# A change to a kernel

A Trainium2 kernel in raw Bass. Each change is traced through the code before it is run; then its result is given, and at the end why.

## The inputs

From the reference program:

~~~python
kernel_name = 'mk_flamingo_gated_d1_seqx_r8_20ba4e'
~~~

The reference program's inputs, by name, type and shape:

~~~text
x: float32 [1, 1024, 128]
ctx_768: float32 [1, 6404, 96]
g_xattn: float32 [1]
g_ffn: float32 [1]
L0_xattn_Wq: float32 [128, 128]
L0_xattn_bq: float32 [128]
L0_xattn_Wk: float32 [96, 128]
L0_xattn_bk: float32 [128]
L0_xattn_Wv: float32 [96, 128]
L0_xattn_bv: float32 [128]
L0_ffn_W1: float32 [8, 128, 512]
L0_ffn_b1: float32 [8, 512]
L0_ffn_W2: float32 [8, 512, 128]
L0_ffn_b2: float32 [8, 128]
L0_ffn_Wr: float32 [128, 8]
L0_ffn_br: float32 [8]
~~~

## The kernel

This version passes the check below. Parts that the changes do not touch are left out, as marked.

~~~python
import itertools
from contextlib import ExitStack
import concourse.bass as bass
from concourse import mybir
F32 = mybir.dt.float32
F32R = mybir.dt.float32r
I32 = mybir.dt.int32
U32 = mybir.dt.uint32
ALU = mybir.AluOpType
ACT = mybir.ActivationFunctionType
AX = mybir.AxisListType
P = 128
BANK = 512
BLOCK_TILES = [2, 3, 3]
NB = len(BLOCK_TILES)
FIRST_TILE = [sum(BLOCK_TILES[:b]) for b in range(NB)]
# ... lines 17 to 21 left out
H_RING = 4
W_RING = 2
WARM_UP = 10
WARM_FOLD = 4
# ... lines 26 to 44 stand in the diff
SECOND_ROW_UNIT = 11
TURNED_BY_VECTOR = 9
GATHER_UNIT = 19
def load_columns(nc, engine, row, last):
    return list(nc.values_load_multi_w_load_instructions(
        row, engines=[engine], min_val=0, max_val=last,
        skip_runtime_bounds_check_because="the row is a count of experts held to E - 1, times a constant")[1])
def attention_experts(nc, x, ctx, g_xattn, g_ffn, wq, bq, wk, bk, wv, bv, w1, b1, w2, b2, wr, br, out):
    _, NTOK, D = x.shape
    _, NKEY, C = ctx.shape
    HID = wq.shape[1]
    E, _, H = w1.shape
    NT = NTOK // P
    FULL = NKEY // P
    TAIL = NKEY - FULL * P
    NC = FULL + 1
    CA = C + 1
    NG = -(-NC // NATURAL_GROUP)
    NW = -(-NC // WINDOW)
    UNITS = -(-NC // 2)
# ... lines 65 to 67 left out
    PLACED_LAST = NB - 2
    SLOT_TILES = (TOP * PLACED * P + E * (P - 1)) // P
    LOADS = -(-SLOT_TILES // LOAD_GROUP) * LOAD_GROUP
    SPAN_TILES = BLOCK_TILES[-1]
    SPAN = SPAN_TILES * P
    SCALE = float(HID) ** -0.5
    MAXN = max(BLOCK_TILES) * P
    assert D == P and HID == P and H == HC * P and sum(BLOCK_TILES) == NT and TAIL > 0 and C == 96 and SPAN <= BANK
    assert NB == 3 and E * P <= 3 * SPAN
    xv = x.rearrange("a (p t) d -> p (a t) d", t=NT)
    outv = out.rearrange("a (p t) d -> p (a t) d", t=NT)
# ... lines 79 to 83 left out
    def unit_chunks(i):
        return range(2 * i, min(2 * i + 2, NC))
    NMAX = -(-NKEY // BANK)
    assert NMAX == NW and WINDOW * P == BANK and NB == 3
    STAGE_KEY = 2 * STAGE_UNITS * P
# ... lines 89 to 95 stand in the diff
    SLOTS = [(r, t, key, min(PASS[r], ROUND_KEYS[r][1] - key), ROUND_AT[r] + w)
             for r in range(ROUNDS) for w, key in enumerate(range(*ROUND_KEYS[r], PASS[r])) for t in range(BLOCK_TILES[ROUND_BLOCK[r]])]
# ... lines 98 to 110 stand in the diff
        last_chunk = ((e + 1) * H - 1) // C
        return last_chunk // 2
    with ExitStack() as stack:
        def sb(name, shape, dt=F32):
            return stack.enter_context(nc.sbuf_tensor(name, shape, dt))
        def sem(name):
            return stack.enter_context(nc.semaphore(name))
        raw = sb("raw", [P, NC, C])
        ctx_both = sb("ctx_both", [P, 2, NC * CA], F32R)
        ctx_hi, ctx_lo = ctx_both[:, 0, :], ctx_both[:, 1, 0:NC * C]
# ... lines 121 to 123 left out
        cl = ctx_lo.rearrange("p (j c) -> p j c", c=C)
        w1_hi = ctxT_hi[:, 0:E * H]
        w1_lo = ctxT_lo[:, 0:E * H]
# ... lines 127 to 133 left out
        def weights_slot(e):
            r = e % W_SLOTS
            return w_raw[:, r, :, :] if r < W_RING else raw_slots[:, r - W_RING, :, :]
# ... lines 137 to 156 left out
        tok = sb("tok", [P, NT, D])
        norm = sb("norm", [P, NT, D])
        stats = sb("stats", [P, 2, NT, 6])
        mv = sb("mv", [P, 2, NT, 2])
        veps = sb("veps", [P, 2, NT])
        rstd = sb("rstd", [P, 2, NT])
        lean = sb("lean", [P, NT])
# ... lines 164 to 182 left out
        cmp_eq = sb("cmp_eq", [P, 3, E, E])
        rank = sb("rank", [P, NT, E])
# ... lines 185 to 234 left out
        gain = sb("gain", [P, TOP, PLACED])
        r_dram = nc.dram_tensor("routing", [E, SPAN], F32).ap()
# ... lines 237 to 243 stand in the diff
        small_in, x_in, w_consts_in = sem("small_in"), sem("x_in"), sem("w_consts_in")
        x_later_in = sem("x_later_in")
# ... lines 246 to 251 left out
        rows_turned, rows_copied, psum_ones = sem("rows_turned"), sem("rows_copied"), sem("psum_ones")
        fold_made, fold_copied = sem("fold_made"), sem("fold_copied")
        var_ready, rstd_ready, norm_ready, first_norm = sem("var_ready"), sem("rstd_ready"), sem("norm_ready"), sem("first_norm")
# ... lines 255 to 265 left out
        w1_hi_ready, w2_hi_ready, w_lo_ready = sem("w1_hi_ready"), sem("w2_hi_ready"), sem("w_lo_ready")
# ... lines 267 to 274 left out
        lean_ready, w1_lo_split, w2_lo_split = sem("lean_ready"), sem("w1_lo_split"), sem("w2_lo_split")
# ... lines 276 to 281 left out
        def width(b):
            return BLOCK_TILES[b] * P
        def tiles(b):
# ... lines 285 to 301 stand in the diff
                engine.wait_ge(pool_lo_ready, u - POOL_LO.start + 1)
            else:
                engine.wait_ge(lo_ready, u + 1 - (len(POOL_LO) if u >= UNITS else 0))
        def ex_whole(u, js, n):
            return shared[:, E * P + (u % P_RING) * 2 * P * BLOCK_TILES[0]:][:, 0:len(js) * n].rearrange("p (k n) -> p k n", n=n)
        def x_home(b):
            return [UB[0], ps[:, TURNED_BY_VECTOR % 4, :], UB[1]][b]
        def flat(pair):
            return pair.rearrange("p k n -> p (k n)")
        assert max(POST_FIRST.values()) < UNITS and max(POST_PLACED.values()) < UNITS and max(POST_LAST.values()) < SLOT_TILES
        LAST_TILES = slice(FIRST_TILE[-1], NT)
        END_PARTS = [range(0, SPAN_TILES - 1), range(SPAN_TILES - 1, SPAN_TILES)]
        def last_tiles(part):
            return slice(FIRST_TILE[-1] + END_PARTS[part][0], FIRST_TILE[-1] + END_PARTS[part][-1] + 1)
        def end_columns(part):
            return slice(END_PARTS[part][0] * P, (END_PARTS[part][-1] + 1) * P)
# ... lines 318 to 328 stand in the diff
        NB1 = BLOCK_TILES[PLACED_LAST]
        CHOICE = ps[:, 4, :]
        bounds = list(itertools.accumulate([NB1 * E, NB1 * E * E, NB1 * E, NB1, PLACED, E, PLACED * E, TOP * PLACED, E], initial=0))
        lg_p = CHOICE[:, bounds[0]:bounds[1]].rearrange("p (t e) -> p t e", e=E)
        cmp_p = CHOICE[:, bounds[1]:bounds[2]].rearrange("p (t e f) -> p t e f", e=E, f=E)
# ... lines 334 to 340 left out
        assert bounds[9] <= BANK
# ... lines 342 to 347 left out
        HID_AT = [2 * H, 2 * H + SPAN, 2 * H + 2 * SPAN, H]
        assert H_RING == 4 and SPAN <= H and 2 * H + 3 * SPAN <= P_RING * 2 * MAXN
        def hid(buf, u):
            at = HID_AT[u % H_RING]
            return buf[:, :, :].rearrange("p r n -> p (r n)")[:, at:at + SPAN]
        assert NB * UNITS % 2 == 0
        block = stack.enter_context(nc.Block())
        @block.sync
        def _(sync):
            sync.dma_start(tok[:, tiles(0), :], xv[:, tiles(0), :]).then_inc(x_in, 16)
            sync.dma_start(wk_sb[0:C, :], wk).then_inc(small_in, 16)
            sync.dma_start(wk_sb[C:CA, :], bk.rearrange("(a h) -> a h", a=1)).then_inc(small_in, 16)
            for g in range(NG):
                js = group_chunks(g)
                whole = min(js[-1] + 1, FULL)
                sync.dma_start(raw[:, js[0]:whole, :], ctxv[:, js[0]:whole, :]).then_inc(ctx_in[g], 16)
                if g == 0:
                    later = slice(BLOCK_TILES[0], NT)
                    sync.dma_start(tok[:, later, :], xv[:, later, :]).then_inc(x_later_in, 16)
            sync.wait_ge(pad_zeroed, 1)
            sync.dma_start(raw[0:TAIL, FULL, :], ctx[0, FULL * P:NKEY, :]).then_inc(ctx_in[NG - 1], 16)
            sync.dma_start(wv_sb[0:C, 0:HID], wv).then_inc(w_consts_in, 16)
            sync.dma_start(wv_sb[C:CA, 0:HID], bv.rearrange("(a h) -> a h", a=1)).then_inc(w_consts_in, 16)
# ... lines 371 to 382 left out
            for e in range(E):
                if e == W_RING:
                    sync.wait_ge(ctx_lo_ready, NG)
                if e >= W_SLOTS:
                    sync.wait_ge(w_lo_ready, e - W_SLOTS + 1)
                slot, landed = weights_slot(e), w_in[e % W_SLOTS]
                sync.dma_start(slot[:, 0, :], w1[e]).then_inc(landed, 16)
                sync.dma_start(slot[:, 1, :].rearrange("p (c d) -> p c d", d=D),
# ... lines 391 to 401 stand in the diff
            def fetch_routing(e):
                if e == 0:
# ... lines 404 to 432 left out
        def _(pool):
# ... lines 434 to 443 left out
            def inverse_deviation(k):
                which, b = k // NB, k % NB
                pool.wait_ge(var_ready, k + 1)
                nc.gpsimd.tensor_tensor(rstd[:, which, tiles(b)], veps[:, which, tiles(b)],
                                        minus_half[:, tiles(b)], ALU.pow).then_inc(rstd_ready, 1)
            def normalize(k):
# ... lines 450 to 454 left out
                last.then_inc(norm_ready, 1)
# ... lines 456 to 462 left out
            nc.gpsimd.memset(ch[0:TAIL, FULL, C:CA].bitcast(F32), 1.0).then_inc(ones_ready, 1)
# ... lines 464 to 466 left out
            def split_ctxT(w):
                js = window_chunks(w)
                n = len(js) * P
                keys = slice(js[0] * P, js[0] * P + n)
                pool.wait_ge(ctxT_f_ready, w + 1)
                nc.gpsimd.tensor_tensor(ctxT_lo[0:C, keys], ctxT_f[w % len(ctxT_f)][0:C, 0:n],
                                        ctxT_hi[0:C, keys].bitcast(F32), ALU.subtract).then_inc(ctxT_lo_ready, 1)
            def split_ctx(g):
                js = group_chunks(g)
                hi = ch[:, js[0]:js[-1] + 1, 0:C]
                pool.wait_ge(ctx_in[g], 16 if js[-1] < FULL else 32)
                nc.gpsimd.tensor_copy(hi, raw[:, js[0]:js[-1] + 1, :]).then_inc(ctx_hi_ready, 1)
                pool.wait_ge(ctx_hi_ready, g + 1)
                nc.gpsimd.tensor_tensor(cl[:, js[0]:js[-1] + 1, :], raw[:, js[0]:js[-1] + 1, :],
# ... lines 481 to 490 stand in the diff
            for w in range(7, TURNED_BY_VECTOR):
                split_ctxT(w)
            for g in range(3, NG):
                split_ctx(g)
            for u in POOL_LO:
                js = unit_chunks(u)
                n = width(0)
                pool.wait_ge(ex_ready, u + 1)
                pool.wait_ge(ex_used, u - P_RING + 1)
                nc.gpsimd.tensor_tensor(ex_pair(ex_lo, u % P_RING, js, n), ex_whole(u, js, n),
                                        ex_pair(ex_hi, u % P_RING, js, n).bitcast(F32), ALU.subtract).then_inc(pool_lo_ready, 1)
            pool.wait_ge(ctx_lo_ready, NG)
            step(nc.gpsimd.memset(wv_sb[:, HID:HID + 1], 0.0))
            nc.gpsimd.memset(wv_sb[C:CA, HID:HID + 1], 1.0).then_inc(column_ready, 1)
# ... lines 505 to 522 left out
            inverse_deviation(NB)
            normalize(NB)
# ... lines 525 to 532 stand in the diff
                                        w2_hi[:, e, :, :].rearrange("p c d -> p (c d)").bitcast(F32),
                                        ALU.subtract).then_inc(w_lo_ready, 1)
            def place_rows(t):
                for k in range(TOP):
# ... lines 537 to 550 stand in the diff
                if j % LOAD_GROUP == 0:
                    columns[:] = load_columns(nc, mybir.EngineType.Pool, column_of[0:1, 1, j:j + LOAD_GROUP], (E - 1) * P)
                at = columns[j % LOAD_GROUP]
                pool.wait_ge(ys_copied, j + 1)
                half = ys[:, j % Y_RING, 0, :]
# ... lines 556 to 564 stand in the diff
                pool.wait_ge(ys_stored[r], 16 * len(range(r, SLOT_TILES, Y_RING)))
            for t in range(PLACED):
# ... lines 567 to 576 left out
        @block.scalar
        def _(act):
# ... lines 579 to 585 left out
            nc.scalar.activation(bias_col[:, :], UB[1][0:CA, 2 * CA + P:2 * CA + P + 1], ACT.Copy,
                                 scale=SCALE).then_inc(fold_copied, 1)
            def copy_ctxT_hi(w):
                js = window_chunks(w)
# ... lines 590 to 592 left out
                if w == 0:
                    act.wait_ge(psum_ones, 1)
                nc.scalar.copy(ctxT_hi[0:rows_, js[0] * P:js[0] * P + n],
                               window_bank(w)[0:rows_, 0:n]).then_inc(ctxT_hi_ready, 1)
            def copy_ctxT_whole(w):
                n = len(window_chunks(w)) * P
                nc.scalar.copy(ctxT_f[w][0:C, 0:n], window_bank(w)[0:C, 0:n]).then_inc(ctxT_f_ready, 1)
            def copy_x(b):
                act.wait_ge(x_turned, b + 1)
                nc.scalar.copy(xT[:, span(b)], x_home(b)[:, 0:width(b)]).then_inc(x_copied, 1)
            def copy_qk(b):
# ... lines 604 to 606 left out
                nc.scalar.activation(q_hi[:, span(b)], UB[1][0:CA, 0:width(b)], ACT.Identity,
                                     bias=bias_col[:, :]).then_inc(q_hi_ready, 1)
# ... lines 609 to 624 left out
            def beside_first_block(i):
# ... lines 626 to 633 left out
                if i == 3:
                    nc.scalar.copy(q_second[0:C, :], q_hi[0:C, span(0)].bitcast(F32)).then_inc(q_second_ready, 1)
# ... lines 636 to 639 left out
            def post(b, i):
                n = width(b)
                if step_at(b, i, "u_copy"):
                    act.wait_ge(ex_used, (b + 1) * UNITS)
                    n_u = n if b else 2 * n
                    nc.scalar.copy(u_sb[:, 0:n_u], UB[b % 2][0:CA, 0:n_u]).then_inc(u_copied, 1)
                if step_at(b, i, "first_copy"):
                    act.wait_ge(first_projected, 1)
                    nc.scalar.activation(first_share, UB[0][:, N0 * (HID + 1):N0 * (HID + 2)], ACT.Exp)
# ... lines 649 to 658 stand in the diff
                        nc.scalar.copy(xT_hi[:, :], UB[b % 2][:, 0:n])
                    nc.scalar.copy(xT[:, span(b)], UB[b % 2][:, 0:n]).then_inc(x_copied, 1)
                if step_at(b, i, "exp"):
                    act.wait_ge(soft_in, b + 1)
                    nc.scalar.activation(le[:, tiles(b), :], ld[:, tiles(b), :], ACT.Exp).then_inc(exp_ready, 1)
                if step_at(b, i, "copy_r"):
# ... lines 665 to 668 left out
            def round_first(e):
                act.wait_ge(scores_ready, (NB - 1) * UNITS + ((e + 1) * HC - 1) // 2 + 1)
                act.wait_ge(w_in[e % W_SLOTS], 32 * (e // W_SLOTS + 1))
                nc.scalar.copy(w1_hi[:, e * H:(e + 1) * H], weights_slot(e)[:, 0, :]).then_inc(w1_hi_ready, 1)
            def round_second(e):
                act.wait_ge(ex_used, (NB - 1) * UNITS + split_unit(e) + 1)
                nc.scalar.copy(w2_hi[:, e, :, :].rearrange("p c d -> p (c d)"), weights_slot(e)[:, 1, :]).then_inc(w2_hi_ready, 1)
# ... lines 676 to 680 left out
            for b in range(NB):
                n = width(b)
                for i in range(UNITS):
                    u = b * UNITS + i
                    js = unit_chunks(i)
                    act.wait_ge(scores_ready, u + 1)
# ... lines 687 to 693 stand in the diff
                    whole = ex_whole(u, js, n) if u in POOL_LO else scores
                    nc.scalar.activation(whole, scores, ACT.Exp).then_inc(ex_ready, 1)
# ... lines 696 to 708 left out
            def rectify_slots(j):
                act.wait_ge(hs_turned, j + 1)
                if j < 2:
                    act.wait_ge(ex_used, NB * UNITS - 2 + j)
                else:
                    act.wait_ge(ys_made, j - 1)
                nc.scalar.activation(hsT(ex_hi, j), hsT_bank(j)[:, 0:H], ACT.Relu).then_inc(hs_hi_ready, 1)
# ... lines 716 to 720 left out
            def rectify(u):
# ... lines 722 to 729 left out
                nc.scalar.activation(src, src, ACT.Relu, bias=cols[:, u:u + 1]).then_inc(h_ready, 1)
# ... lines 731 to 748 left out
        def _(dve):
# ... lines 750 to 754 left out
            def statistics(which, b):
                for t in range(BLOCK_TILES[b]):
                    last = nc.vector.bn_stats(stats[:, which, FIRST_TILE[b] + t, :], tok[:, FIRST_TILE[b] + t, :])
                step(last)
                for t in range(BLOCK_TILES[b]):
                    last = nc.vector.bn_aggr(mv[:, which, FIRST_TILE[b] + t, :], stats[:, which, FIRST_TILE[b] + t, :])
                step(last)
                nc.vector.tensor_scalar(veps[:, which, tiles(b)], mv[:, which, tiles(b), 1], EPS, None,
                                        ALU.add).then_inc(var_ready, 1)
            def split_q(b):
                dve.wait_ge(q_hi_ready, b + 1)
                nc.vector.scalar_tensor_tensor(out=q_lo[:, span(b)], in0=UB[1][0:C, 0:width(b)],
                                               scalar=bias_col[0:C, :],
                                               in1=q_hi[0:C, span(b)].bitcast(F32), op0=ALU.add,
                                               op1=ALU.subtract).then_inc(q_lo_ready, 1)
            def reduce_max(s):
                r, t, _, w, place = SLOTS[s]
                dve.wait_ge(max_scores, s + 1)
                nc.vector.tensor_reduce(pmax[:, FIRST_TILE[ROUND_BLOCK[r]] + t, place:place + 1], max_home(s)[:, 0:w], AX.X,
                                        ALU.max).then_inc(max_reduced, 1)
            def finish_max(r):
                ts = tiles(ROUND_BLOCK[r])
                dve.wait_ge(max_reduced, SLOTS_UNTIL[r])
                nc.vector.tensor_reduce(nmax[:, ts], pmax[:, ts, ROUND_AT[r]:ROUND_AT[r] + PLACES[r] + (1 if r == 1 else 0)], AX.X, ALU.max,
                                        negate=True).then_inc(nmax_ready, 1)
            def row_max(r):
                b = ROUND_BLOCK[r]
                dve.wait_ge(max_row, r + 1)
                row = q_second[C:CA, :] if r == 1 else q_hi[C:CA, span(b)]
                ins = nc.vector.tensor_tensor(row, row_bank(r)[C:CA, 0:width(b)], q_hi[C:CA, span(b)].bitcast(F32), ALU.add)
                ins.then_inc(row_ready, 1)
                if r == 1:
                    dve.wait_ge(row_ready, 2)
                    nc.vector.tensor_tensor(drop[C:CA, :], q_second[C:CA, :].bitcast(F32), q_hi[C:CA, span(0)].bitcast(F32),
                                            ALU.subtract).then_inc(drop_ready, 1)
            def split_window(w):
                js = window_chunks(w)
                keys = slice(js[0] * P, js[0] * P + len(js) * P)
                dve.wait_ge(ctxT_hi_ready, w + 1)
# ... lines 794 to 801 stand in the diff
            for t in range(BLOCK_TILES[0]):
                last = nc.vector.tensor_scalar(norm[:, t, :], tok[:, t, :], mv[:, 0, t, 0:1], rstd[:, 0, t:t + 1],
                                               ALU.subtract, ALU.mult)
            last.then_inc(first_norm, 1)
            dve.wait_ge(x_later_in, 16)
            statistics(0, 1)
            split_q(0)
            for s in range(SLOTS_UNTIL[0]):
# ... lines 810 to 816 stand in the diff
                n, ts = width(b), tiles(b)
                nt = BLOCK_TILES[b]
                bank = UB[b % 2]
                proj = bank[:, 0:nt * (HID + 1)].rearrange("p (t h) -> p t h", h=HID + 1)
                if step_at(b, i, "gate"):
                    dve.wait_ge(projected, b + 1)
                    if b == 0:
                        for t in range(nt):
# ... lines 825 to 839 left out
                if step_at(b, i, "scale"):
# ... lines 841 to 845 left out
                    last.then_inc(norm_ready, 1)
# ... lines 847 to 850 left out
                if step_at(b, i, "split"):
                    dve.wait_ge(x_copied, NB + b + 1)
                    nc.vector.tensor_tensor(xT_lo[:, :], xT[:, span(b)], xT_hi[:, :].bitcast(F32),
                                            ALU.subtract).then_inc(xT_lo_ready, 1)
                if step_at(b, i, "shift"):
                    dve.wait_ge(logits_ready, b + 1)
                    dve.wait_ge(w_consts_in, 8 * 16)
                    logits = bank[:, 0:nt * E].rearrange("p (t e) -> p t e", e=E)
                    bias = br_sb[:, :].unsqueeze(1).to_broadcast([P, nt, E])
                    from_ = lg[:, ts, :]
                    if b == PLACED_LAST:
                        from_ = lg_p
                        nc.vector.tensor_tensor(lg_p, logits, bias, ALU.add)
                    step(nc.vector.tensor_tensor(lg[:, ts, :], logits, bias, ALU.add))
                    step(nc.vector.tensor_reduce(lmax[:, ts], from_, AX.X, ALU.max))
                    nc.vector.tensor_tensor(ld[:, ts, :], from_,
                                            lmax[:, ts].unsqueeze(2).to_broadcast([P, nt, E]),
                                            ALU.subtract).then_inc(soft_in, 1)
                if step_at(b, i, "compare"):
                    own = lg[:, ts, :].unsqueeze(3).to_broadcast([P, nt, E, E])
                    other = (lg_p if b == PLACED_LAST else lg[:, ts, :]).unsqueeze(2).to_broadcast([P, nt, E, E])
# ... lines 872 to 884 stand in the diff
                    step(nc.vector.tensor_reduce(esum[:, ts], le[:, ts, :], AX.X, ALU.add))
                    inverse = einv_p if b == PLACED_LAST else einv[:, ts]
                    step(nc.vector.reciprocal(inverse, esum[:, ts]))
                    step(nc.vector.tensor_tensor(le[:, ts, :], le[:, ts, :],
                                                 inverse.unsqueeze(2).to_broadcast([P, nt, E]), ALU.mult))
                if step_at(b, i, "pick"):
                    step(nc.vector.scalar_tensor_tensor(out=picked[:, ts, :], in0=rank_p if b == PLACED_LAST else rank[:, ts, :], scalar=2.0,
# ... lines 892 to 894 left out
                if step_at(b, i, "share"):
                    nc.vector.tensor_tensor(routed[:, ts, :], picked[:, ts, :],
                                            pinv[:, ts].unsqueeze(2).to_broadcast([P, nt, E]),
# ... lines 898 to 927 left out
                if step_at(b, i, "tiles"):
# ... lines 929 to 941 left out
            def split_first(e):
                dve.wait_ge(w1_hi_ready, e + 1)
                nc.vector.tensor_tensor(w1_lo[:, e * H:(e + 1) * H], weights_slot(e)[:, 0, :],
                                        w1_hi[:, e * H:(e + 1) * H].bitcast(F32), ALU.subtract).then_inc(w1_lo_split, 1)
            def split_second(e):
                dve.wait_ge(w2_hi_ready, e + 1)
                nc.vector.tensor_tensor(w2_lo[:, e, :, :].rearrange("p c d -> p (c d)"), weights_slot(e)[:, 1, :],
                                        w2_hi[:, e, :, :].rearrange("p c d -> p (c d)").bitcast(F32),
                                        ALU.subtract).then_inc(w2_lo_split, 1)
            def split_slots(j):
                dve.wait_ge(xs_hi_ready, j + 1)
                nc.vector.tensor_tensor(xs_lo[:, j % 2, :], XS_BANK, xs_hi[:, j % 2, :].bitcast(F32),
                                        ALU.subtract).then_inc(xs_lo_ready, 1)
            for b in range(NB):
                n = width(b)
                for i in range(UNITS):
                    u = b * UNITS + i
                    js = unit_chunks(i)
                    if b + 1 < NB and i == ROW_UNIT:
                        row_max(b + 2)
# ... lines 962 to 984 stand in the diff
                        finish_max(b + 2)
                    for later, unit in SPLIT_UNIT.items():
# ... lines 987 to 995 left out
            def slot_columns(j):
                columns[j // LOAD_GROUP % 2] = load_columns(nc, mybir.EngineType.DVE, column_of[0:1, 0, j:j + LOAD_GROUP], (E - 1) * H)
            for v in range(SLOT_TILES + 1):
                if v < SLOT_TILES:
# ... lines 1000 to 1007 stand in the diff
                        dve.wait_ge(hs_turned, v - 1)
                    nc.vector.tensor_tensor(h_sum[:, v % 2, :], hs_bank(v)[:, 0:H],
                                            bias_1[:, bass.ds(columns[v // LOAD_GROUP % 2][v % LOAD_GROUP], H)],
# ... lines 1011 to 1015 left out
                if v >= 1:
                    j = v - 1
                    dve.wait_ge(hs_hi_ready, j + 1)
                    nc.vector.scalar_tensor_tensor(out=hsT(ex_lo, j), in0=hsT_bank(j)[:, 0:H], scalar=0.0,
                                                   in1=hsT(ex_hi, j).bitcast(F32), op0=ALU.max,
                                                   op1=ALU.subtract).then_inc(hs_lo_ready, 1)
                if v < SLOT_TILES:
                    post(NB - 1, v)
            def scale_output(e, part=None):
# ... lines 1025 to 1032 left out
                dst = y_r[:, e % 2, cut] if e else acc
# ... lines 1034 to 1047 left out
            for u in range(FU):
# ... lines 1049 to 1054 left out
                nc.vector.tensor_tensor(hid(ex_lo, u), bank_of_hidden(u)[:, 0:SPAN], hid(ex_hi, u).bitcast(F32),
                                        ALU.subtract).then_inc(h_lo_ready, 1)
# ... lines 1057 to 1074 left out
        def _(pe):
# ... lines 1076 to 1088 left out
            def turn_window(w):
                js = window_chunks(w)
                pe.wait_ge(ctx_in[js[0] // NATURAL_GROUP], 16 if js[-1] < FULL else 32)
# ... lines 1092 to 1095 left out
                elif w >= TURNED_BY_VECTOR:
                    pe.wait_ge(max_reduced, SLOTS_UNTIL[0] - (1 if w == TURNED_BY_VECTOR else 0))
# ... lines 1098 to 1100 left out
            def turn_x(which, b, bank):
                if which == 0 and b == 0:
                    pe.wait_ge(first_norm, 1)
                else:
                    pe.wait_ge(norm_ready, which * NB + b)
                for t in range(BLOCK_TILES[b]):
                    last = nc.tensor.transpose(bank[:, t * P:(t + 1) * P], norm[:, FIRST_TILE[b] + t, :], ident[:, :])
                last.then_inc(x_turned, 1)
            def make_qk(b):
                dst = UB[1][0:CA, 0:width(b)]
                pe.wait_ge(fold_copied, 1)
                pe.wait_ge(x_copied, b + 1)
                nc.tensor.matmul(dst, mq_sb[:, :], xT[:, span(b)], start=True, stop=True).then_inc(qk_made, 1)
            def score_for_max(s):
                r, t, key, w, place = SLOTS[s]
                b = ROUND_BLOCK[r]
                ft = FIRST_TILE[b] + t
                if s >= 2:
                    pe.wait_ge(max_reduced, s - 1)
                elif s == 1:
                    pe.wait_ge(q_lo_ready, 1)
                if r in (1, 3) and s <= SLOTS_UNTIL[r - 1] + 1:
                    pe.wait_ge(row_ready, r)
                if r == 1 and s <= SLOTS_UNTIL[0] + 1:
                    pe.wait_ge(ctxT_lo_split, NW - TURNED_BY_VECTOR)
                pe.wait_ge(ctxT_hi_ready, (key + w - 1) // BANK + 1)
                if key + w > TURNED_BY_VECTOR * BANK:
                    pe.wait_ge(ones_ready, 1)
                pe.wait_ge(q_hi_ready, b + 1)
                for at in range(0, w, BANK):
                    n = min(BANK, w - at)
                    last = nc.tensor.matmul(max_home(s)[:, at:at + n], q_hi[:, ft * P:(ft + 1) * P],
                                            ctxT_hi[0:CA, key + at:key + at + n], start=True, stop=True)
                last.then_inc(max_scores, 1)
            def turn_max(r):
                b = ROUND_BLOCK[r]
                pe.wait_ge(nmax_ready, r + 1)
                pe.wait_ge(max_reduced, SLOTS_UNTIL[r])
                if r == 1:
                    pe.wait_ge(q_lo_ready, NB)
                for t in range(BLOCK_TILES[b]):
# ... lines 1142 to 1180 left out
            def scores(b, i):
                u = b * UNITS + i
                n = width(b)
# ... lines 1184 to 1186 left out
                if b == 0:
                    window = unit_chunks(i)[-1] // WINDOW
# ... lines 1189 to 1191 left out
                        pe.wait_ge(ctxT_lo_split, window + 1 - TURNED_BY_VECTOR)
                q = q_second[:, :] if round_of(b, i) == 1 else q_hi[:, span(b)]
# ... lines 1194 to 1206 stand in the diff
                    last = nc.tensor.matmul(dst, ctxT_lo[0:C, keys], q_hi[0:C, span(b)], start=False, stop=True)
                last.then_inc(scores_ready, 1)
            def values(b, i):
                u = b * UNITS + i
                n = width(b)
                js = unit_chunks(i)
                stage = round_of(b, i) == 1
                dst = UB[b % 2][:, n:2 * n] if stage else UB[b % 2][:, 0:n]
                first, final = {0: (0, 2 * STAGE_UNITS - 1), 1: (2 * STAGE_UNITS, NC - 1)}.get(round_of(b, i), (0, NC - 1))
# ... lines 1216 to 1218 left out
                if b == 0:
                    g = js[-1] // NATURAL_GROUP
# ... lines 1221 to 1233 left out
            def post(b, i):
                n, nt = width(b), BLOCK_TILES[b]
                bank = UB[b % 2]
                if step_at(b, i, "project"):
# ... lines 1238 to 1242 left out
                    if b == 0:
                        pe.wait_ge(drop_ready, 1)
                        for t in range(nt):
                            at = nt * (HID + 1) + t
# ... lines 1247 to 1270 left out
                if step_at(b, i, "count"):
                    pe.wait_ge(chosen_ready, PLACED_LAST + 1)
# ... lines 1273 to 1286 left out
            def slot_columns(j):
                columns[j // LOAD_GROUP % 2] = load_columns(nc, mybir.EngineType.PE, column_of[0:1, 0, j:j + LOAD_GROUP], (E - 1) * H)
            def slot_hidden(j):
# ... lines 1290 to 1297 stand in the diff
                dst = hs_bank(j)[:, 0:H]
                nc.tensor.matmul(dst, xs_hi[:, j % 2, :], w1_hi[:, bass.ds(at, H)], start=True, stop=False)
                nc.tensor.matmul(dst, xs_hi[:, j % 2, :], w1_lo[:, bass.ds(at, H)], start=False, stop=False)
                nc.tensor.matmul(dst, xs_lo[:, j % 2, :], w1_hi[:, bass.ds(at, H)], start=False, stop=True).then_inc(hs_made, 1)
            def turn_slot_hidden(j):
                pe.wait_ge(hs_summed, j + 1)
                if j < 2:
                    wait_lo(pe, NB * UNITS - 1)
                else:
                    pe.wait_ge(hs_lo_ready, j - 1)
                for c in range(HC):
                    last = nc.tensor.transpose(hsT_bank(j)[:, c * P:(c + 1) * P], h_sum[:, j % 2, c * P:(c + 1) * P], ident[:, :])
                last.then_inc(hs_turned, 1)
            def slot_output(j):
# ... lines 1312 to 1318 stand in the diff
                for c in range(HC):
                    hi, lo = hsT(ex_hi, j)[:, c * P:(c + 1) * P], hsT(ex_lo, j)[:, c * P:(c + 1) * P]
                    from_c = w2_both[:, :, c * P:]
                    nc.tensor.matmul(dst, hi, from_c[:, :, bass.ds(at, P)], start=(c == 0), stop=False)
                    last = nc.tensor.matmul(dst[:, 0, :], lo, from_c[:, 0, bass.ds(at, P)], start=False, stop=(c == HC - 1))
# ... lines 1324 to 1333 left out
            def hidden(u):
# ... lines 1335 to 1342 left out
                dst = bank_of_hidden(u)[:, 0:SPAN]
                rows_ = slice(u * P, (u + 1) * P)
                nc.tensor.matmul(dst, w1_hi[:, rows_], xT_hi[:, :], start=True, stop=False)
                nc.tensor.matmul(dst, w1_hi[:, rows_], xT_lo[:, :], start=False, stop=False)
                nc.tensor.matmul(dst, w1_lo[:, rows_], xT_hi[:, :], start=False, stop=True).then_inc(h_made, 1)
            for v in range(NB * UNITS + LAG):
                b, i = divmod(v, UNITS)
                if b == NB:
                    slot_tile(i)
                if b < NB:
# ... lines 1353 to 1359 stand in the diff
                    if b:
                        post(b - 1, i)
                    if b == NB - 1:
# ... lines 1363 to 1365 left out
                        if i == FIRST_SLOTS[0] - 1:
                            pe.wait_ge(columns_ready, 1)
# ... lines 1368 to 1373 stand in the diff
                if c == 0:
                    if e < 2:
# ... lines 1376 to 1378 left out
                dst = y_bank(e)[:, 0:SPAN]
                hi, lo = hid(ex_hi, u), hid(ex_lo, u)
                nc.tensor.matmul(dst, w2_hi[:, e, c, :], hi, start=(c == 0), stop=False)
                nc.tensor.matmul(dst, w2_hi[:, e, c, :], lo, start=False, stop=False)
                nc.tensor.matmul(dst, w2_lo[:, e, c, :], hi, start=False, stop=(c == HC - 1)).then_inc(h_used, 1)
# ... lines 1384 to 1388 left out
            def turn_expert(e, tiles_, bank, done):
                for t in tiles_:
                    at = (t - tiles_[0]) * P
# ... lines 1392 to 1437 left out
~~~

## The check

Each version is built for the chip and then run in the instruction-level simulator with its race detector on. The run must end, and the outputs must be finite and agree with the reference within bounds. A version can fail by a data race, a semaphore race, a deadlock, NaN or inf, wrong values, a read of memory that it has not written, or a refusal by the build. The simulator fills memory that was never written with NaN and refuses most reads of bytes that still belong to an earlier tile.

## Change 1, to the kernel above

~~~diff
--- before.py
+++ after.py
@@ -26,19 +26,18 @@
 WARM_NORM = 6
 EPS = 1e-5
 POST_FIRST = dict(u_copy=3, project=5, first_copy=6, project_second=7, gate=7, residual=8, stats=9, turn=13, logits=14, shift=15, compare=16, exp=17,
-                  rank=18, choose=19, weights=20, pick=21, share=23)
-POST_PLACED = dict(limits=1, u_copy=2, project=3, gate=3, residual=3, stats=4, scale=5, turn=6, logits=7, shift=7, compare=8, exp=8,
-                   rank=9, choose=9, weights=10, count=11, offsets=11, slots=12, tiles=13, pick=14, share=16, gains=20)
-POST_LAST = dict(u_copy=1, project=2, gate=2, residual=2, stats=4, lean=5, normalize=6, turn=8, split=9, logits=9, shift=10,
-                 compare=11, exp=11, rank=12, weights=13, pick=14, share=14, turn_r=15, copy_r=15)
+                  equal=18, rank=18, choose=19, weights=20, pick=21, share=23)
+POST_PLACED = dict(limits=1, u_copy=2, project=3, gate=3, residual=3, stats=3, scale=4, turn=6, logits=7, shift=7, compare=8, exp=8,
+                   equal=9, rank=9, choose=9, weights=10, count=11, offsets=11, slots=12, tiles=13, pick=14, share=16, gains=20)
+POST_LAST = dict(u_copy=1, project=2, gate=2, residual=2, stats=4, lean=5, normalize=6, normalize_last=7, turn=8, split=9, logits=9,
+                 shift=10, compare=11, exp=11, equal=12, rank=13, weights=14, pick=15, share=15, turn_r=16, copy_r=16)
 POST = [POST_FIRST, POST_PLACED, POST_LAST]
 TOP = 2
 LOAD_GROUP = 4
-PLACE_BEHIND = 4
-POOL_SPLITS = 4
+POOL_SPLITS_1, POOL_SPLITS_2 = 4, 3
 ROUND_1 = [4, 6, 9, 11, 12, 15, 17, 20]
-SPLIT_1 = {4: 14, 5: 16, 6: 18, 7: 21}
-SPLIT_2 = {4: 17, 5: 19, 6: 22, 7: 24}
+SPLIT_1 = {4: 15, 5: 16, 6: 18, 7: 21}
+SPLIT_2 = {3: 14, 4: 17, 5: 19, 6: 22, 7: 24}
 FIRST_SLOTS = [23, 24]
 POOL_LO_FROM = 14
 STAGE_UNITS = 12
@@ -89,7 +88,7 @@
     ROUND_BLOCK = [0, 0, 1, 2]
     ROUND_KEYS = [(0, STAGE_KEY), (STAGE_KEY, NKEY), (0, NKEY), (0, NKEY)]
     ROUNDS = len(ROUND_BLOCK)
-    PASS = [2 * BANK] + [BANK] * (ROUNDS - 1)
+    PASS = [2 * BANK] * (ROUNDS - 1) + [BANK]
     PLACES = [-(-(last - first) // p) for (first, last), p in zip(ROUND_KEYS, PASS)]
     ROUND_AT = [0, PLACES[0], 0, 0]
     assert STAGE_KEY % PASS[0] == 0 and ROUND_AT[1] + PLACES[1] < NMAX
@@ -98,13 +97,18 @@
     SLOTS_UNTIL = [sum(PLACES[k] * BLOCK_TILES[ROUND_BLOCK[k]] for k in range(r + 1)) for r in range(ROUNDS)]
     MAX_UNIT = UNITS - 3
     ROW_UNIT = UNITS - 1
-    ROUND_UNITS = {1: (0, 2, SECOND_ROW_UNIT - 2), 2: (0, SECOND_ROW_UNIT - 1, MAX_UNIT), 3: (1, 0, MAX_UNIT)}
+    TWO_PASSES = [15, 17, 18, 20, 21, 23]
+    FIRST_BLOCK_PASSES = [0] + [2 if i in TWO_PASSES else 1 for i in range(1, MAX_UNIT + 1)] + [0] * (UNITS - 1 - MAX_UNIT)
+    assert sum(FIRST_BLOCK_PASSES) == SLOTS_UNTIL[2] - SLOTS_UNTIL[0]
+    assert sum(FIRST_BLOCK_PASSES[0:SECOND_ROW_UNIT - 1]) >= SLOTS_UNTIL[1] - SLOTS_UNTIL[0]
     def slots_at(b, i):
-        for r, (block, first, last) in ROUND_UNITS.items():
-            if block == b and first <= i <= last:
-                n, units = SLOTS_UNTIL[r] - SLOTS_UNTIL[r - 1], last + 1 - first
-                return range(SLOTS_UNTIL[r - 1] + (i - first) * n // units, SLOTS_UNTIL[r - 1] + (i - first + 1) * n // units)
-        return []
+        if b == 0:
+            at = SLOTS_UNTIL[0] + sum(FIRST_BLOCK_PASSES[0:i])
+            return range(at, at + FIRST_BLOCK_PASSES[i])
+        if b + 1 == NB or i > MAX_UNIT:
+            return []
+        n, places = SLOTS_UNTIL[3] - SLOTS_UNTIL[2], MAX_UNIT + 1
+        return range(SLOTS_UNTIL[2] + i * n // places, SLOTS_UNTIL[2] + (i + 1) * n // places)
     def round_of(b, i):
         return b + 1 if b or i >= STAGE_UNITS else 0
     def split_unit(e):
@@ -237,7 +241,7 @@
         x_slots = nc.dram_tensor("x_slots", [SLOT_TILES * P, D], F32).ap()
         y_slots = nc.dram_tensor("y_slots", [SLOT_TILES * P, D], F32).ap()
         ps = stack.enter_context(nc.psum_tensor("ps", [P, 8, BANK], F32))
-        SPAIR = [ps[:, 0:2, :], ps[:, 2:4, :]]
+        UNIT_BANKS = [ps[:, 0:2, :], ps[:, 2:4, :]]
         MPAIR = ps[:, 4:6, :]
         UB = [ps[:, 6, :], ps[:, 7, :]]
         UPAIR = ps[:, 6:8, :]
@@ -285,17 +289,28 @@
             return slice(FIRST_TILE[b], FIRST_TILE[b] + BLOCK_TILES[b])
         def span(b):
             return slice(FIRST_TILE[b] * P, (FIRST_TILE[b] + BLOCK_TILES[b]) * P)
-        QK_UNIT = {1: 2, 2: 6}
-        TURN_X_UNIT = {2: 4}
-        SPLIT_UNIT = {1: 3, 2: 7}
+        QK_UNIT = {1: 2, 2: 8}
+        TURN_X_UNIT = {2: 6}
+        SPLIT_UNIT = {1: 3, 2: 9}
         ROWS_UNIT = SECOND_ROW_UNIT + 2
         def window_bank(w):
             return ps[:, [5, 6, 7, 5][w - TURNED_BY_VECTOR] if w >= TURNED_BY_VECTOR else w % 4, :]
         assert NW == TURNED_BY_VECTOR + 4
         def row_bank(r):
             return UB[1] if r == 1 else MPAIR[:, 0, :]
+        def unit_scores(u, js):
+            b = u // UNITS
+            n = width(b)
+            if b == 0:
+                return ps[:, u % 2, 0:len(js) * n].rearrange("p (k n) -> p k n", n=n)
+            return UNIT_BANKS[(u + 1) % 2][:, 0:len(js), 0:n]
         def max_home(s):
-            return flat(UPAIR if s % 2 else MPAIR) if s < SLOTS_UNTIL[0] else MPAIR[:, s % 2, :]
+            if s < SLOTS_UNTIL[0]:
+                return flat(UPAIR if s % 2 else MPAIR)
+            if s < SLOTS_UNTIL[2]:
+                return flat(MPAIR if s % 2 else UNIT_BANKS[1])
+            return MPAIR[:, s % 2, :]
+        assert UNITS % 2 == 0 and SLOTS_UNTIL[0] % 2 == 0 and 2 * width(0) == BANK
         POOL_LO = range(POOL_LO_FROM, UNITS)
         def wait_lo(engine, u):
             if u in POOL_LO:
@@ -318,11 +333,11 @@
         def step_at(b, i, name):
             return POST[b].get(name) == i
         def bank_of_hidden(u):
-            return ps[:, [1, 0, 3, 2][u % 4], :]
+            return ps[:, [3, 2, 1, 0][u % 4], :]
         def hs_bank(j):
+            return ps[:, 2 + j % 2, :]
+        def hsT_bank(j):
             return ps[:, j % 2, :]
-        def hsT_bank(j):
-            return ps[:, 2 + j % 2, :]
         def ys_bank(j):
             return ps[:, 4 + j % 2, 0:2 * P]
         XS_BANK = UB[1][:, 0:P]
@@ -391,11 +406,12 @@
                                w2[e].rearrange("(c p) d -> p c d", p=P)).then_inc(landed, 16)
             for pair in range(E // 2):
                 split = W_RING + pair
-                if split < POOL_SPLITS:
+                if split < POOL_SPLITS_1:
                     sync.wait_ge(w_lo_ready, split + 1)
                 else:
-                    sync.wait_ge(w1_lo_split, split - POOL_SPLITS + 1)
-                    sync.wait_ge(w2_lo_split, split - POOL_SPLITS + 1)
+                    sync.wait_ge(w1_lo_split, split - POOL_SPLITS_1 + 1)
+                if split >= POOL_SPLITS_2:
+                    sync.wait_ge(w2_lo_split, split - POOL_SPLITS_2 + 1)
                 for e in range(2 * pair, 2 * pair + 2):
                     row = b1[e:e + 1, :].partition_broadcast(P).rearrange("p a n -> p (a n)")
                     sync.dma_start(bias_1[:, e * H:(e + 1) * H], row).then_inc(bias_1_in, 16)
@@ -481,10 +497,10 @@
                                         hi.bitcast(F32), ALU.subtract).then_inc(ctx_lo_ready, 1)
             for w in range(0, 4):
                 split_ctxT(w)
-            split_ctx(0)
+            for g in range(0, 2):
+                split_ctx(g)
             inverse_deviation(2)
             normalize(2)
-            split_ctx(1)
             for w in range(4, 7):
                 split_ctxT(w)
             split_ctx(2)
@@ -525,8 +541,11 @@
             inverse_deviation(NB + 1)
             def split_weights(e):
                 pool.wait_ge(w1_hi_ready, e + 1)
-                nc.gpsimd.tensor_tensor(w1_lo[:, e * H:(e + 1) * H], weights_slot(e)[:, 0, :],
-                                        w1_hi[:, e * H:(e + 1) * H].bitcast(F32), ALU.subtract)
+                first = nc.gpsimd.tensor_tensor(w1_lo[:, e * H:(e + 1) * H], weights_slot(e)[:, 0, :],
+                                                w1_hi[:, e * H:(e + 1) * H].bitcast(F32), ALU.subtract)
+                if e >= POOL_SPLITS_2:
+                    first.then_inc(w_lo_ready, 1)
+                    return
                 pool.wait_ge(w2_hi_ready, e + 1)
                 nc.gpsimd.tensor_tensor(w2_lo[:, e, :, :].rearrange("p c d -> p (c d)"),
                                         weights_slot(e)[:, 1, :],
@@ -537,14 +556,12 @@
                     nc.gpsimd.indirect_dma_start(x_slots[:, :], bass.IndirectOffsetOnAxis(ap=slot[:, k, t:t + 1], axis=0),
                                                  norm[:, t, :], None).then_inc(rows_placed, 16)
             pool.wait_ge(norm_ready, 2 * NB - 2)
-            for e in range(PLACE_BEHIND):
+            for e in range(POOL_SPLITS_1):
                 split_weights(e)
             pool.wait_ge(slots_ready, 1)
             pool.wait_ge(zeroes_in, 16)
             for t in range(PLACED):
                 place_rows(t)
-            for e in range(PLACE_BEHIND, POOL_SPLITS):
-                split_weights(e)
             pool.wait_ge(columns_ready, 1)
             pool.wait_ge(bias_2_in, 16)
             def sum_slots(j):
@@ -556,9 +573,10 @@
                 step(nc.gpsimd.tensor_tensor(half, half, ys[:, j % Y_RING, 1, :], ALU.add))
                 nc.gpsimd.tensor_tensor(half, half, bias_2[:, bass.ds(at, P)], ALU.add).then_inc(ys_summed, 1)
             columns = []
-            sum_slots(0)
+            for j in range(3):
+                sum_slots(j)
             inverse_deviation(2 * NB - 1)
-            for j in range(1, SLOT_TILES):
+            for j in range(3, SLOT_TILES):
                 sum_slots(j)
             pool.wait_ge(hs_turned, SLOT_TILES)
             for r in range(Y_RING):
@@ -649,10 +667,12 @@
                     nc.scalar.copy(first_proj, UB[0][:, 0:N0 * (HID + 1)].rearrange("p (t h) -> p t h", h=HID + 1)).then_inc(first_copied, 1)
                 if step_at(b, i, "normalize"):
                     act.wait_ge(lean_ready, 1)
-                    for t in range(FIRST_TILE[b], FIRST_TILE[b] + BLOCK_TILES[b]):
-                        last = nc.scalar.activation(norm[:, t, :], tok[:, t, :], ACT.Identity, bias=lean[:, t:t + 1],
-                                                    scale=rstd[:, 1, t:t + 1])
-                    last.then_inc(norm_ready, 1)
+                    for t in range(FIRST_TILE[b], NT - 1):
+                        nc.scalar.activation(norm[:, t, :], tok[:, t, :], ACT.Identity, bias=lean[:, t:t + 1],
+                                             scale=rstd[:, 1, t:t + 1])
+                if step_at(b, i, "normalize_last"):
+                    nc.scalar.activation(norm[:, NT - 1, :], tok[:, NT - 1, :], ACT.Identity, bias=lean[:, NT - 1:NT],
+                                         scale=rstd[:, 1, NT - 1:NT]).then_inc(norm_ready, 1)
                 if step_at(b, i, "turn"):
                     act.wait_ge(x_turned, NB + b + 1)
                     if b == NB - 1:
@@ -687,7 +707,7 @@
                     if u >= P_RING:
                         act.wait_ge(ex_used, u - P_RING + 1)
                         wait_lo(act, u - P_RING)
-                    scores = SPAIR[u % 2][:, 0:len(js), 0:n]
+                    scores = unit_scores(u, js)
                     nc.scalar.activation(ex_pair(ex_hi, u % P_RING, js, n), scores, ACT.Exp)
                     if u == POOL_LO.start:
                         act.wait_ge(ctxT_lo_ready, TURNED_BY_VECTOR)
@@ -794,8 +814,8 @@
                 nc.vector.tensor_tensor(ctxT_lo[0:C, keys], window_bank(w)[0:C, 0:len(js) * P], ctxT_hi[0:C, keys].bitcast(F32),
                                         ALU.subtract).then_inc(ctxT_lo_split, 1)
             step(nc.vector.memset(pmax[:, tiles(0), ROUND_AT[1] + PLACES[1]:ROUND_AT[1] + PLACES[1] + 1], 0.0))
-            nc.vector.memset(flat(SPAIR[0])[C:CA, :], 1.0)
-            nc.vector.memset(flat(SPAIR[1])[C:CA, :], 1.0).then_inc(psum_ones, 1)
+            nc.vector.memset(flat(UNIT_BANKS[0])[C:CA, :], 1.0)
+            nc.vector.memset(flat(UNIT_BANKS[1])[C:CA, :], 1.0).then_inc(psum_ones, 1)
             dve.wait_ge(x_in, 16)
             statistics(0, 0)
             dve.wait_ge(rstd_ready, 1)
@@ -810,7 +830,6 @@
                 reduce_max(s)
             finish_max(0)
             row_max(0)
-            statistics(0, 2)
             for w in range(TURNED_BY_VECTOR, NW - 1):
                 split_window(w)
             def post(b, i):
@@ -872,13 +891,15 @@
                     nc.vector.tensor_tensor(cmp_gt[:, 0:nt, :, :], other, own, ALU.is_gt)
                     equal = cmp_p if b == PLACED_LAST else cmp_eq[:, 0:nt, :, :]
                     step(nc.vector.tensor_tensor(equal, other, own, ALU.is_equal))
-                if step_at(b, i, "rank"):
+                if step_at(b, i, "equal"):
                     dve.wait_ge(earlier_ready, 1)
                     equal = cmp_p if b == PLACED_LAST else cmp_eq[:, 0:nt, :, :]
                     step(nc.vector.tensor_tensor(equal, equal,
                                                  earlier[:, :, :].unsqueeze(1).to_broadcast([P, nt, E, E]),
                                                  ALU.mult))
                     step(nc.vector.tensor_tensor(equal, equal, cmp_gt[:, 0:nt, :, :], ALU.add))
+                if step_at(b, i, "rank"):
+                    equal = cmp_p if b == PLACED_LAST else cmp_eq[:, 0:nt, :, :]
                     step(nc.vector.tensor_reduce(rank_p if b == PLACED_LAST else rank[:, ts, :], equal, AX.X, ALU.add))
                 if step_at(b, i, "weights"):
                     dve.wait_ge(exp_ready, b + 1)
@@ -962,23 +983,29 @@
                     if b == 0 and i == SECOND_ROW_UNIT:
                         dve.wait_ge(q_second_ready, 1)
                         row_max(1)
-                    for s in slots_at(b, i):
+                    slots = slots_at(b, i)
+                    for s in slots if b else slots[0:1]:
                         reduce_max(s)
                     if u not in POOL_LO:
                         dve.wait_ge(ex_ready, u + 1)
                         if u >= P_RING:
                             dve.wait_ge(ex_used, u - P_RING + 1)
-                        whole = SPAIR[u % 2][:, 0:len(js), 0:n]
+                        whole = unit_scores(u, js)
                         nc.vector.tensor_tensor(ex_pair(ex_lo, u % P_RING, js, n), whole,
                                                 ex_pair(ex_hi, u % P_RING, js, n).bitcast(F32),
                                                 ALU.subtract).then_inc(lo_ready, 1)
-                    for e in range(POOL_SPLITS, E):
-                        if b == NB - 1 and i == SPLIT_1[e]:
+                    if b == 0:
+                        for s in slots[1:2]:
+                            reduce_max(s)
+                    for e in range(E):
+                        if b == NB - 1 and i == SPLIT_1.get(e):
                             split_first(e)
-                        if b == NB - 1 and i == SPLIT_2[e]:
+                        if b == NB - 1 and i == SPLIT_2.get(e):
                             split_second(e)
                     if b == 0 and i == 1:
                         split_window(NW - 1)
+                    if b == 0 and i == 2:
+                        statistics(0, 2)
                     if b == 0 and i == SECOND_ROW_UNIT - 2:
                         finish_max(1)
                     if b + 1 < NB and i == MAX_UNIT:
@@ -1000,8 +1027,8 @@
                     if v == 0:
                         dve.wait_ge(columns_ready, 1)
                         slot_columns(0)
-                        dve.wait_ge(w_lo_ready, POOL_SPLITS)
-                        dve.wait_ge(w2_lo_split, E - POOL_SPLITS)
+                        dve.wait_ge(w_lo_ready, POOL_SPLITS_1)
+                        dve.wait_ge(w2_lo_split, E - POOL_SPLITS_2)
                         dve.wait_ge(bias_1_in, 16 * E)
                     dve.wait_ge(hs_made, v + 1)
                     if v >= 2:
@@ -1194,13 +1221,13 @@
                 if u < 2:
                     pe.wait_ge(ctxT_f_ready, TURNED_BY_VECTOR)
                     pe.wait_ge(x_copied, 2)
-                if u >= 2:
+                if u >= 2 and u != UNITS:
                     if u - 2 in POOL_LO:
                         pe.wait_ge(ex_ready, u - 1)
                     else:
                         wait_lo(pe, u - 2)
                 for k, j in enumerate(unit_chunks(i)):
-                    dst = SPAIR[u % 2][:, k, 0:n]
+                    dst = unit_scores(u, unit_chunks(i))[:, k, :]
                     keys = slice(j * P, (j + 1) * P)
                     nc.tensor.matmul(dst, ctxT_hi[0:CA, keys], q, start=True, stop=False)
                     nc.tensor.matmul(dst, ctxT_hi[0:C, keys], q_lo[:, span(b)], start=False, stop=False)
@@ -1290,8 +1317,8 @@
                 at = columns[j // LOAD_GROUP % 2][j % LOAD_GROUP]
                 pe.wait_ge(xs_lo_ready, j + 1)
                 if j == 0:
-                    pe.wait_ge(w_lo_ready, POOL_SPLITS)
-                    pe.wait_ge(w1_lo_split, E - POOL_SPLITS)
+                    pe.wait_ge(w_lo_ready, POOL_SPLITS_1)
+                    pe.wait_ge(w1_lo_split, E - POOL_SPLITS_1)
                     wait_lo(pe, NB * UNITS - 2)
                 if j >= 2:
                     pe.wait_ge(hs_summed, j - 1)
@@ -1312,7 +1339,7 @@
                 at = columns[j // LOAD_GROUP % 2][j % LOAD_GROUP]
                 pe.wait_ge(hs_lo_ready, j + 1)
                 if j == 0:
-                    pe.wait_ge(w2_lo_split, E - POOL_SPLITS)
+                    pe.wait_ge(w2_lo_split, E - POOL_SPLITS_2)
                 if j >= 2:
                     pe.wait_ge(ys_copied, j - 1)
                 dst = ys_bank(j).rearrange("p (k d) -> p k d", k=2)
@@ -1353,7 +1380,8 @@
                     scores(b, i)
                     if b == 0:
                         beside_first_block(i)
-                    for s in slots_at(b, i):
+                    slots = slots_at(b, i)
+                    for s in slots if b else slots[0:1]:
                         score_for_max(s)
                     if b + 1 < NB and i == ROW_UNIT:
                         turn_max(b + 2)
@@ -1368,6 +1396,9 @@
                             slot_columns(0)
                 if v >= LAG:
                     values(*divmod(v - LAG, UNITS))
+                if b == 0:
+                    for s in slots[1:2]:
+                        score_for_max(s)
             def expert_out(u):
                 e, c = divmod(u, HC)
                 pe.wait_ge(h_lo_ready, u + 1)
~~~

### Trace

**Step 1. Inventory, in diff order.**
- Schedules: `equal` and `normalize_last` are new post steps. `PLACE_BEHIND` goes, and `POOL_SPLITS` becomes `POOL_SPLITS_1, POOL_SPLITS_2 = 4, 3`. `SPLIT_2` gains key 3.
- `PASS`: rounds 1 and 2 now use 1024-key passes. This touches `PLACES`, `SLOTS`, `SLOTS_UNTIL` and the columns of `pmax`.
- `slots_at`: a new table `FIRST_BLOCK_PASSES` puts one or two passes per unit of block 0, from unit 1.
- `SPAIR` is renamed `UNIT_BANKS`. `QK_UNIT`, `TURN_X_UNIT` and `SPLIT_UNIT` move for block 2.
- `unit_scores`: block 0 uses bank 0 or 1 alone; later blocks use swapped pairs. `max_home` gains banks 2,3 for even slots and 4,5 for odd slots of rounds 1 and 2.
- `bank_of_hidden`, `hs_bank` and `hsT_bank` are permuted over banks 0 to 3.
- Sync: the waits on `w1_lo_split` and `w2_lo_split` are separated.
- Pool: `split_ctx(1)` moves ahead of `inverse_deviation(2)`; `split_weights(3)` does only the first half; three `sum_slots` run before the last `inverse_deviation`.
- Scalar: `normalize` is cut in two; exp reads `unit_scores`.
- Vector: `statistics(0, 2)` moves to unit 2; rank is cut in two; `reduce_max` is issued around the unit's lo split; the weight-split loops change.
- Tensor: the `u - 2` wait is skipped at `u == UNITS`; scores go to `unit_scores`; a second pass per unit follows `values`.

**Step 2. Sizes.** `NW == TURNED_BY_VECTOR + 4` gives 13, so with `WINDOW` = 4 chunks NC lies in 49 to 52. `assert UNITS % 2 == 0` then leaves UNITS = 26 (NC 51 or 52). MAX_UNIT is 23 and ROW_UNIT 25. STAGE_KEY is 2·12·128 = 3072. Full tiles plus a tail put NKEY in 6401 to 6655.

PLACES: 3072/1024 = 3; (3329 to 3583)/1024 gives 4; 7; and 13 at 512. SLOTS_UNTIL = 6, 14, 35, 74. `ROUND_AT[1] + PLACES[1]` is 7, below 13.

FIRST_BLOCK_PASSES has 1 + 23 + 2 = 26 entries, and their sum is 23 + 6 = 29 = 35 − 6. Entries 0 to 9 sum to 9, at least 8. All the asserts hold, so the schedule table itself builds.

**Step 3. Which slots land in which unit?** Unit 0: empty. Unit 1: `at` = 6 + 0, one pass, range(6, 7). Unit 2: slot 7. Unit 9: slot 14. Unit 15: slots 20, 21. Unit 23: 33, 34. Round 1 (slots 6 to 13) is finished by unit 8, before `finish_max(1)` at unit 9, which needs `max_reduced` 14. The removed table began round 1 at unit 2, so slot 6 has moved one unit earlier. Which waits belong to slot 6?

**Step 4. Slot 6 on the tensor queue.** At v = 1 the queue issues `scores(0, 1)`, then `beside_first_block(1)`, then `score_for_max(6)`. There `SLOTS[6]` has r = 1, and the printed lines apply:
`if r == 1 and s <= SLOTS_UNTIL[0] + 1:` / `pe.wait_ge(ctxT_lo_split, NW - TURNED_BY_VECTOR)`.
6 ≤ 7 holds, so the queue stops until `ctxT_lo_split` is at least 4.

**Step 5. Who gives the four increments?** `split_window` carries `.then_inc(ctxT_lo_split, 1)`. Before the unit loop it runs for `range(TURNED_BY_VECTOR, NW - 1)` = 9, 10, 11: value 3. The fourth is `if b == 0 and i == 1: split_window(NW - 1)`, inside the vector loop. The pool's `split_ctxT` increments `ctxT_lo_ready`, a different semaphore. No other increment is printed, and the scores wait `window + 1 - TURNED_BY_VECTOR` fits exactly one increment per window from 9 to 12.

**Step 6. The vector queue at unit 1.** In order after the change:
- `slots = slots_at(b, i)` is range(6, 7);
- `for s in slots if b else slots[0:1]: reduce_max(s)` issues `reduce_max(6)`, which begins `dve.wait_ge(max_scores, s + 1)`, that is 7;
- the lo split of unit 1;
- `slots[1:2]`, which is empty;
- the weight loop, inactive in block 0;
- `split_window(12)`.

`max_scores` reaches 6 from round 0; the seventh increment comes from `score_for_max(6)`. So the vector queue waits at `reduce_max(6)` for the tensor queue, which waits in `score_for_max(6)` for `split_window(12)`, which stands later in the same vector queue. The Trainium skill's PSUM page calls VectorE's queue strict FIFO, so the split cannot overtake. The cycle has no way out.

**Step 7. Can anything earlier relieve it?** Under the old table, unit 1 had no slot, so `split_window(12)` ran before `reduce_max(6)` at unit 2. The diff leaves the split at unit 1 behind the reduction. The wait is on a completed count, not on timing, so no schedule avoids it. The lines of `beside_first_block` on the tensor side are left out, but tensor instructions cannot be the vector's split.

**Step 8. Does an earlier hang come from `statistics(0, 2)`?** The pool's `inverse_deviation(2)` needs `var_ready` 3, now raised in unit 2. Before it the pool has done `split_ctxT` 0 to 3 and context groups 0 and 1. Of `ctxT_lo`, units 0 to 2 read windows 0 and 1 only, so that move alone would go through. In this version unit 2 is never reached on the vector queue, and the pool stalls there as a consequence.

**Step 9. PSUM of block 0.** One bank holds both chunks at n = 256: 512 fp32 exactly. The group for k = 0 ends before k = 1 starts, so the second `start=True` clears bits nobody still needs; this agrees with the skill's PSUM page. Slot 6 uses banks 2,3, and slot 7 banks 4,5. Bank 5 is window 12's bank, and slot 7 repeats the same `ctxT_lo_split` wait, so that reuse is guarded.

**Step 10. Remaining places, briefly.**
- Weights: pool does w1 for 0 to 3, giving four `w_lo_ready`; w2 for 0 to 2 on the pool and 3 to 7 on the vector give E − 3 = 5 `w2_lo_split`. The waits `E - POOL_SPLITS_2` match.
- For split 3, sync waits for `w_lo_ready` 4 and `w2_lo_split` 1, which covers both halves.
- `normalize_last` increments `norm_ready` after the earlier tiles on the same queue. Whether those have fully landed is a lesser question, not reached.
- At `u == UNITS` (26) the pair is `UNIT_BANKS[1]`, last used by an even max slot, 34. The wait guarding it against slot 34's reduction comes from left-out lines or later maxima waits; this is not decided here.

**Step 11. Weighing.** The cycle of steps 4 to 6 is met in unit 1 of block 0, on every schedule, and precedes any wrong value or race in the later blocks. The forecast is a deadlock: tensor waiting for `ctxT_lo_split` 4 with 3 present, vector waiting for `max_scores` 7 with 6 present.

Verdict before the run: it deadlocks (chance of passing: 3 in 100).

### Result

The version deadlocked.

~~~text
DeadlockException: Deadlock detected!
simulate(): machine quiescent with 32 timeline(s) still parked — deadlock:
  core 0 I-1488: parked on SemWait { wait: SyncWait { sync_type: semaphore, id: 152, ant_name: Some("max_scores"), wait_mode: sem_ge_imm, wait_value: Some(7), wait_reg: None }, receive_overhead_ns: 7 }
  core 0 I-232: parked on SemWait { wait: SyncWait { sync_type: semaphore, id: 132, ant_name: Some("var_ready"), wait_mode: sem_ge_imm, wait_value: Some(3), wait_reg: None }, receive_overhead_ns: 35 }
[cut]
~~~

## Trying a fix

Steps 4 to 6 found this fault. The vector queue's `max_scores` 7 is `reduce_max(6)`; the pool's `var_ready` 3 is the consequence named in step 8. The rest is cut. The repair tried puts `split_window(12)` before that reduction; unit 0 keeps the new pass table.

~~~diff
--- before.py
+++ after.py
@@ -1003,5 +1003,5 @@
                         if b == NB - 1 and i == SPLIT_2.get(e):
                             split_second(e)
-                    if b == 0 and i == 1:
+                    if b == 0 and i == 0:
                         split_window(NW - 1)
                     if b == 0 and i == 2:
~~~

The fourth `ctxT_lo_split` now comes after unit 0's lo split and before `reduce_max(6)`, so slot 6 can be scored. The risk is in left-out lines: window 12 must be turned and copied no later than `beside_first_block(1)`. The old place of the split makes that likely. Later parts of the change, such as slot sums ahead of the last `inverse_deviation`, run for the first time and may hide a second fault. Chance of passing: 77 in 100.

The patched version passed the check.

The run confirms that slot 6 can stay in unit 1, and the check finds no second fault behind the first; the patched version was not run on a chip. The patch cures the fault. Another place to mend is slot 6's own wait in `score_for_max`. The forecast guessed at left-out lines for where window 12 is turned and copied; the pass bears the guess out.

## Why change 1 failed

The deciding rule is in the code: each engine's waits stand in its program order. A count must not be raised behind a wait that needs it. The skill's strict FIFO for VectorE agrees.

Before the change, `ROUND_UNITS` began round 1 at unit 2, after the split.

Slot 6 does not need the split. It reads keys 3072 to 4095 of `ctxT_hi` and writes banks 2 and 3. Slot 7 writes bank 5, which holds window 12. A chip would hang too, by the same rule (not run).

The trace in hindsight. The forecast of a deadlock was right. Steps 4 to 6 decided it, and they hold.

The message bears out step 8's stalled pool. The part of it shown does not print the tensor wait of step 11; that rests on the code.

Step 10 left the guard at `u == UNITS` to left-out or later lines. A printed line closes it: `turn_max(2)` in unit 25 waits for `max_reduced` at `SLOTS_UNTIL[2]` = 35, before unit 26's scores. Its doubt about `normalize_last` is not settled by the deadlock; the patched version keeps those lines and passes in the simulator.

To carry over. When a schedule change moves a cross-engine step earlier, list the waits that step carries, and check that the instruction raising each count does not stand behind a wait for that step, on the consumer's in-order queue or through a chain of waits over other queues.
